# A change to a kernel

A Trainium2 kernel in raw Bass. Each change is traced through the code before it is run; then its result is given, and at the end why.

## The reference

~~~python
import numpy as np
import jax
import jax.numpy as jnp
def _softmax(x, axis=-1):
    return jax.nn.softmax(x, axis=axis)
def _gelu(x):
    return jax.nn.gelu(x, approximate=True)
def _silu(x):
    return jax.nn.silu(x)
def _sigmoid(x):
    return jax.nn.sigmoid(x)
def _layernorm(x, axis=-1, eps=1e-05):
    m = jnp.mean(x, axis=axis, keepdims=True)
    v = jnp.var(x, axis=axis, keepdims=True)
    return (x - m) / jnp.sqrt(v + eps)
def _scatter_add(tgt, idx, src, axis=0):
    return tgt.at[idx].add(src)
def _segment_sum(src, seg, n):
    return jax.ops.segment_sum(src, seg, n)
kernel_name = 'mk_adj_resnorm_d2_adj_r2_981c21'
def setup_inputs(seed: int=0):
    np.random.seed(seed)
    _w = jnp.asarray
    def _rec_inputs():
        import jax
        import jax.numpy as jnp
        _gk = jax.random.key(seed)
        x = -0.0002928 + 1 * jax.random.normal(jax.random.fold_in(_gk, 1), (4096, 256), jnp.float32)
        _a = jax.random.bernoulli(jax.random.fold_in(_gk, 2), 0.00195312, (4096, 4096))
        _a = jnp.logical_or(_a, jnp.eye(4096, dtype=bool))
        _af = _a.astype(jnp.float32)
        _af = _af * jax.random.uniform(jax.random.fold_in(_gk, 3), (4096, 4096), jnp.float32, 0.05, 1)
        adj = _af
        return (x, adj)
    x, adj = _rec_inputs()
    def _L0_gnn_setup():
        import jax, jax.numpy as jnp
        import numpy as np
        N_NODES = 4096
        DIM = 256
        key = jax.random.key(seed)
        k1, k2, k3, k4 = jax.random.split(key, 4)
        x = jax.random.normal(k1, (N_NODES, DIM), dtype=jnp.float32)
        adj = jax.random.uniform(k2, (N_NODES, N_NODES), dtype=jnp.float32)
        bound = 1.0 / np.sqrt(DIM)
        W = jax.random.uniform(k3, (DIM, DIM), minval=-bound, maxval=bound, dtype=jnp.float32)
        b = jax.random.uniform(k4, (DIM,), minval=-bound, maxval=bound, dtype=jnp.float32)
        return {'x': x, 'adj': adj, 'W': W, 'b': b}
    _L0_gnn_all = _L0_gnn_setup()
    _L0_gnn_in = {k: v for k, v in _L0_gnn_all.items() if k in ('W', 'b')}
    del _L0_gnn_all
    def _L1_gnn_setup():
        import jax, jax.numpy as jnp
        import numpy as np
        N = 4096
        D = 256
        key = jax.random.key(seed)
        ks = jax.random.split(key, 6)
        s = 1.0 / np.sqrt(D)
        return {'x': jax.random.normal(ks[0], (N, D), jnp.float32), 'spatial_encoding': jax.random.normal(ks[1], (N, N), jnp.float32), 'edge_encoding': jax.random.normal(ks[2], (N, N), jnp.float32), 'Wq': jax.random.normal(ks[3], (D, D), jnp.float32) * s, 'bq': jnp.zeros((D,), jnp.float32), 'Wk': jax.random.normal(ks[4], (D, D), jnp.float32) * s, 'bk': jnp.zeros((D,), jnp.float32), 'Wv': jax.random.normal(ks[5], (D, D), jnp.float32) * s, 'bv': jnp.zeros((D,), jnp.float32)}
    _L1_gnn_all = _L1_gnn_setup()
    _L1_gnn_in = {k: v for k, v in _L1_gnn_all.items() if k in ('Wq', 'bq', 'Wk', 'bk', 'Wv', 'bv')}
    del _L1_gnn_all
    return {'x': x, 'adj': adj, 'L0_gnn_W': _L0_gnn_in['W'], 'L0_gnn_b': _L0_gnn_in['b'], 'L1_gnn_Wq': _L1_gnn_in['Wq'], 'L1_gnn_bq': _L1_gnn_in['bq'], 'L1_gnn_Wk': _L1_gnn_in['Wk'], 'L1_gnn_bk': _L1_gnn_in['bk'], 'L1_gnn_Wv': _L1_gnn_in['Wv'], 'L1_gnn_bv': _L1_gnn_in['bv']}
def reference(x, adj, L0_gnn_W, L0_gnn_b, L1_gnn_Wq, L1_gnn_bq, L1_gnn_Wk, L1_gnn_bk, L1_gnn_Wv, L1_gnn_bv):
    import jax
    import jax.numpy as jnp
    def _L0_gnn_ref(x, adj, W, b):
        import jax, jax.numpy as jnp
        import numpy as np
        N_NODES = 4096
        DIM = 256
        agg = jnp.matmul(adj, x)
        out = jnp.matmul(agg, W.T) + b
        return jax.nn.relu(out)
    def _L1_gnn_ref(x, spatial_encoding, edge_encoding, Wq, bq, Wk, bk, Wv, bv):
        import jax, jax.numpy as jnp
        import numpy as np
        N = 4096
        D = 256
        q = x @ Wq.T + bq
        k = x @ Wk.T + bk
        v = x @ Wv.T + bv
        scale = 1.0 / jnp.sqrt(jnp.asarray(q.shape[-1], q.dtype))
        a = q @ k.T * scale + spatial_encoding + edge_encoding
        attn = jax.nn.softmax(a, axis=-1)
        return attn @ v
    x = _layernorm(x + _L0_gnn_ref(x, adj, L0_gnn_W, L0_gnn_b), axis=-1)
    x = _layernorm(x + _L1_gnn_ref(x, adj, adj, L1_gnn_Wq, L1_gnn_bq, L1_gnn_Wk, L1_gnn_bk, L1_gnn_Wv, L1_gnn_bv), axis=-1)
    return x
_drawn_inputs = setup_inputs
def setup_inputs(seed=0):
    import zlib
    import numpy as np
    out = dict(_drawn_inputs(seed))
    spreads = {'L1_gnn_bq': (0.0, 0.8), 'L1_gnn_bk': (0.0, 0.8), 'L1_gnn_bv': (0.0, 0.1)}
    factors = {}
    for name, (base, spread) in spreads.items():
        noise = np.random.default_rng([zlib.crc32(name.encode()), seed]).standard_normal(out[name].shape)
        drawn = base * np.exp(spread * noise) if base else spread * noise
        out[name] = jnp.asarray(drawn.astype(out[name].dtype))
    for name, factor in factors.items():
        out[name] = (out[name] * factor).astype(out[name].dtype)
    return out
~~~

## The kernel

This version passes the check below. Parts that the changes do not touch are left out, as marked.

~~~python
import concourse.bass as bass
from concourse import mybir
from contextlib import ExitStack
N, D, P = 4096, 256, 128
TILES = N // P
HALVES = D // P
BANK = 512
GROUPS = N // BANK
GT = BANK // P
AC = 4
ACW = N // AC
JA = ACW // P
SC = 4
SCW = N // SC
HC = N // BANK
S = 32
QUADS = P // S
QW = N // QUADS
PC = 4
CT = TILES // PC
EPS = 1e-5
HI, LO = 0, 1
RSQRT_MAGIC = 0x5F3759DF
NEWTON_STEPS = 3
F32 = mybir.dt.float32
F32R = mybir.dt.float32r
I32 = mybir.dt.int32
# ... lines 28 to 34 stand in the diff
    base = (nc.sbuf_base + 63) // 64 * 64
    KB = 1024
    R_RHS, R_K, R_SPLIT, R_Q, R_WORK, R_SMALL = (base + k * KB for k in (0, 64, 128, 144, 148, 196))
    def at(name, shape, dt, offset):
        return nc.alloc_sbuf_tensor_at(name, shape, dt, offset=offset)
    rhs_split = at("rhs_split", [P, TILES, 2, D], F32R, R_RHS)
# ... lines 41 to 50 left out
    q_stage = at("q_stage", [P, 2, 2, HALVES, BANK], F32R, R_WORK + 8 * KB)
    w_split = at("w_split", [P, 3, 2, HALVES, D], F32R, R_WORK + 24 * KB)
    b0_all = at("b0_all", [P, D], F32, R_WORK + 36 * KB)
    bv_all = at("bv_all", [P, D], F32, R_WORK + 37 * KB)
    x1b = at("x1b", [P, 2, D], F32, R_WORK + 38 * KB)
    scores = at("scores", [P, N], F32, R_WORK)
    dealt = at("dealt", [P, QUADS, QW], F32, R_WORK + 16 * KB)
# ... lines 58 to 60 left out
    def little(name, shape, dt=F32):
        words = 1
        for n in shape[1:]:
            words *= n
        t = at(name, shape, dt, small[0])
# ... lines 66 to 80 stand in the diff
    row_max = little("row_max", [P, 1])
    neg_max = little("neg_max", [P, 2, 1])
    row_sum_of = little("row_sum_of", [P, 2, SC])
    row_sum = little("row_sum", [P, 1])
    inv_sum = little("inv_sum", [P, 2, 1])
    with ExitStack() as ctx:
        def psum(name):
            return ctx.enter_context(nc.psum_tensor(name, [P, BANK], F32))
        def sem(name):
            return ctx.enter_context(nc.semaphore(name))
        s_pair = [ctx.enter_context(nc.psum_tensor(f"s_pair{i}", [P, 2, BANK], F32)) for i in range(2)]
        s_bank = [s_pair[i // 2][:, i % 2, :] for i in range(4)]
        t_bank = [psum(f"t_bank{i}") for i in range(2)]
        o_bank = [psum(f"o_bank{i}") for i in range(2)]
        w0_loaded = sem("w0_loaded")
        w_loaded = sem("w_loaded")
        const_loaded = sem("const_loaded")
# ... lines 98 to 110 left out
        a_ready = sem("a_ready")
        a_used = sem("a_used")
        agg_read = sem("agg_read")
# ... lines 114 to 120 stand in the diff
        g_loaded = [sem(f"g_loaded{i}") for i in range(2)]
        g_transposed = sem("g_transposed")
        g_hi = sem("g_hi")
# ... lines 124 to 129 stand in the diff
        q_loaded = [sem(f"q_loaded{i}") for i in range(2)]
        adj_loaded = [sem(f"adj_loaded{i}") for i in range(2)]
        p_dealt = [sem(f"p_dealt{i}") for i in range(QUADS)]
# ... lines 133 to 137 left out
        p_ready = sem("p_ready")
        pT_raw = sem("pT_raw")
# ... lines 140 to 150 stand in the diff
        ln_eps = sem("ln_eps")
# ... lines 152 to 157 stand in the diff
            engine.sem_inc(held[name], 1)
        block = ctx.enter_context(nc.Block())
        def by_quadrant(bank):
            return bank.rearrange("p (a n) -> p a n", a=QUADS)
        def k_nodes(i, slot, part, half):
            return (k_split[:, part, half, :].rearrange("p (a n) -> p a n", a=QUADS)
                    [:, :, bass.ds((2 * i + slot) * P, P)])
        @block.sync
        def _(sp):
            sp.dma_start(w_raw[:, 0], w0T).then_inc(w0_loaded, 16)
            def load_x0(i, slot, again):
                if again:
                    sp.wait_ge(x0_split, 2 * i + slot - 1)
                sp.dma_start(x0_raw[:, slot], xT[2 * i + slot]).then_inc(x0_loaded[slot], 16)
            load_x0(0, 0, False)
            load_x0(0, 1, False)
            for n, w in enumerate((wqT, wkT, wvT)):
                sp.dma_start(w_raw[:, n + 1], w).then_inc(w_loaded, 16)
            sp.dma_start(b0_all[:, :], b0.partition_broadcast(P)).then_inc(const_loaded, 16)
            sp.dma_start(bv_all[:, :], bv.partition_broadcast(P)).then_inc(const_loaded, 16)
# ... lines 178 to 183 stand in the diff
                sp.dma_start(resid[:, slot], x[slot]).then_inc(x_loaded[slot], 16)
            with sp.Fori(1, GROUPS // 2) as i:
                for slot in range(2):
                    load_x0(i, slot, True)
            def load_a(t):
                for c in range(AC):
                    sp.wait_ge(a_ready, AC * (t - 1) + c + 1)
                    sp.dma_start(a_raw[:, c], adjT[t][:, c]).then_inc(a_loaded[c], 16)
            load_a(1)
            with sp.Fori(1, TILES // 2) as i:
                for slot in range(2):
                    load_a(2 * i + slot)
                    sp.wait_ge(x_added, 2 * i + slot - 1)
                    sp.dma_start(resid[:, slot], x[2 * i + slot]).then_inc(x_loaded[slot], 16)
            sp.wait_ge(a_ready, AC * TILES)
            def load_group(i, slot, again):
                g = 2 * i + slot
                if again:
                    sp.wait_ge(g_transposed, HALVES * (g - 1))
                for s in range(2):
                    sp.wait_ge(x1_stored[s], 16 * GT // 2 * (g + 1))
# ... lines 205 to 211 left out
            def load_adj(t, c):
                sp.dma_start(adj_ring[:, c % 2], adj[t][:, bass.ds(c * SCW, SCW)]).then_inc(adj_loaded[c % 2], 16)
            load_adj(0, 0)
            load_adj(0, 1)
            for slot in range(2):
                sp.wait_ge(q_stored[slot], 16 * GT)
            for slot in range(2):
                sp.dma_start(q_tile[:, slot].bitcast(F32), q_dram[slot]).then_inc(q_loaded[slot], 16)
            sp.wait_ge(x_added, TILES)
            for slot in range(2):
                sp.wait_ge(x1b_stored[slot], 16 * TILES // 2)
            for slot in range(2):
                sp.dma_start(resid[:, slot], x1b_dram[slot]).then_inc(x1b_loaded[slot], 16)
                sp.wait_ge(q_stored[slot], 16 * GT * GROUPS // 2)
            def feed(i, slot, before, last):
                t = 2 * i + slot
                for c in (2, 3):
                    sp.wait_ge(s_ready, SC * t + c - 1)
                    load_adj(t, c)
                if not last:
                    if before >= 1:
                        sp.wait_ge(s_product, SC * t)
                        sp.dma_start(q_tile[:, 1 - slot].bitcast(F32), q_dram[t + 1]
                                     ).then_inc(q_loaded[1 - slot], 16)
                    for c in (0, 1):
                        sp.wait_ge(s_ready, SC * t + c + 3)
                        load_adj(t + 1, c)
                if before >= 2:
                    sp.wait_ge(o_read, t - 1)
                    sp.dma_start(resid[:, slot], x1b_dram[t]).then_inc(x1b_loaded[slot], 16)
                for a in range(QUADS):
# ... lines 243 to 251 stand in the diff
                feed(i, 0, 2, False)
                feed(i, 1, 2, False)
# ... lines 254 to 256 left out
        def _(pe):
# ... lines 258 to 285 left out
            def aggregate(t, slot, again):
                if again:
                    pe.wait_ge(agg_read, t - 1)
                for c in range(AC):
                    pe.wait_ge(a_ready, AC * t + c + 1)
                    for j in range(JA):
# ... lines 292 to 295 left out
                        done = pe.matmul(o_bank[slot][:, D:2 * D], a_split[:, slot, c, LO, cols],
                                         rhs_split[:, jt, HI, :], start=False, stop=(jt == TILES - 1))
                    done.then_inc(a_used, 1)
            aggregate(0, 0, False)
            aggregate(1, 1, False)
            with pe.Fori(1, TILES // 2) as i:
# ... lines 302 to 308 stand in the diff
                pe.wait_ge(g_loaded[slot], 16 * (i + 1))
                for h in range(HALVES):
                    if again:
                        pe.wait_ge(g_split, HALVES * (g - 1) + h + 1)
                    for k in range(GT):
# ... lines 314 to 316 left out
            def project_columns(i, slot, which, again):
                g = 2 * i + slot
                for half in range(HALVES):
                    r = 2 * which + half
                    if again:
                        pe.wait_ge(qkv_ready, 6 * (g - 1) + r + 1)
# ... lines 323 to 332 left out
            def project_v(i, slot, again):
                g = 2 * i + slot
                for pair in range(2):
                    r = 4 + pair
                    if again:
                        pe.wait_ge(qkv_ready, 6 * (g - 1) + r + 1)
                    elif pair == 0:
                        pe.wait_ge(agg_read, TILES)
                    project_rows(result_bank[r], slot, pair,
                                 lambda part, h: w_split[:, 2, part, h, :]).then_inc(qkv_product, 1)
            def qkv_group(i, slot, again, last):
                g = 2 * i + slot
                pe.wait_ge(g_split, HALVES * (g + 1))
# ... lines 346 to 358 left out
            def score(i, slot, again):
                t = 2 * i + slot
                pe.wait_ge(q_loaded[slot], 16 * (i + 1))
                for c in range(SC):
                    if again or c >= 2:
                        pe.wait_ge(s_ready, SC * t + c - 1)
                    for b in range(2):
                        cols = slice((2 * c + b) * BANK, (2 * c + b + 1) * BANK)
                        for h in range(HALVES):
                            done = three_passes(s_bank[2 * (c % 2) + b],
                                                lambda part: q_tile[:, slot, part, h, :],
# ... lines 370 to 375 stand in the diff
                for c in range(HC):
                    pe.wait_ge(pT_ready, HC * t + c + 1)
                    for k in range(GT):
                        jt = c * GT + k
                        pe.matmul(o_bank[slot][:, :], pT_split[:, c % 4, HI, k, :], rhs_split[:, jt, :, :],
                                  start=(jt == 0), stop=False)
                        done = pe.matmul(o_bank[slot][:, D:2 * D], pT_split[:, c % 4, LO, k, :],
                                         rhs_split[:, jt, HI, :], start=False, stop=(jt == TILES - 1))
                    done.then_inc(pv_done, 1)
# ... lines 385 to 401 stand in the diff
            act.wait_ge(w0_loaded, 16)
            act.activation(w0_split[:, HI], w_raw[:, 0], ACT.Copy).then_inc(w0_hi, 1)
            def y_group(i, slot, again):
# ... lines 405 to 408 left out
                act.activation(xT_split[:, slot, HI], x0_raw[:, slot], ACT.Copy).then_inc(x0_hi, 1)
            def y_rows(i, slot):
                for pair in range(2):
                    act.wait_ge(y_product, 2 * (2 * i + slot) + pair + 1)
                    act.activation(rhs_split[:, bass.ds(GT * (2 * i + slot) + 2 * pair, 2), HI, :],
                                   s_bank[2 * slot + pair].rearrange("p (k d) -> p k d", k=2),
                                   ACT.Copy).then_inc(y_hi, 1)
# ... lines 416 to 424 left out
            def a_tile(i, slot, again):
                t = 2 * i + slot
                for c in range(AC):
# ... lines 428 to 430 left out
                    act.activation(a_split[:, slot, c, HI], a_raw[:, c], ACT.Copy).then_inc(a_hi, 1)
# ... lines 432 to 434 left out
            for n in range(3):
                act.activation(w_split[:, n, HI], w_raw[:, n + 1], ACT.Copy).then_inc(w_hi, 1)
# ... lines 437 to 439 left out
            result_bank = s_bank + [o[:, :] for o in o_bank]
            def group_hi(i, slot, again):
                g = 2 * i + slot
                for h in range(HALVES):
                    act.wait_ge(g_transposed, HALVES * g + h + 1)
                    if again:
                        act.wait_ge(qkv_product, 6 * (g - 1))
                    act.activation(xT_split[:, slot, HI, h], t_bank[h][:, :], ACT.Copy).then_inc(g_hi, 1)
            def result_hi(i, slot, r, again):
                g = 2 * i + slot
                act.wait_ge(qkv_product, 6 * g + r + 1)
# ... lines 451 to 458 stand in the diff
                else:
                    act.activation(rhs_split[:, bass.ds(GT * g + 2 * (r - 4), 2), HI, :],
                                   result_bank[r].rearrange("p (k d) -> p k d", k=2),
                                   ACT.Copy).then_inc(qkv_hi, 1)
# ... lines 463 to 477 left out
            def exp(t, slot, c):
# ... lines 479 to 481 left out
                act.activation(s, s, ACT.Exp, bias=neg_max[:, slot, :], scale=2.0,
                               accum_out=row_sum_of[:, slot, c:c + 1]).then_inc(p_ready, 1)
            def pT_hi_part(t, c, again):
                act.wait_ge(pT_raw, PC * t + c // 2 + 1)
                if again or c >= 4:
                    act.wait_ge(pv_done, HC * t + c - 3)
                act.activation(pT_split[:, c % 4, HI], pT[:, c // 2 % 2, c % 2 * GT:(c % 2 + 1) * GT],
                               ACT.Copy).then_inc(pT_hi, 1)
            def step(t, slot, before, last):
                for c in range(4):
                    pT_hi_part(t, c, before >= 1)
                for c in range(SC):
                    if not last:
                        exp(t + 1, 1 - slot, c)
                    pT_hi_part(t, 4 + c, True)
# ... lines 497 to 499 left out
            step(1, 1, 1, False)
            with act.Fori(1, TILES // 2 - 1) as i:
                step(2 * i, 0, 2, False)
                step(2 * i + 1, 1, 2, False)
            step(TILES - 2, 0, 2, False)
# ... lines 505 to 533 stand in the diff
            lo_part(w0_split[:, LO], w_raw[:, 0], w0_split[:, HI]).then_inc(w0_ready, 1)
            def y_group(i, slot):
                dve.wait_ge(x0_hi, 2 * i + slot + 1)
                lo_part(xT_split[:, slot, LO], x0_raw[:, slot], xT_split[:, slot, HI]).then_inc(x0_split, 1)
            def y_rows(i, slot):
                for pair in range(2):
                    dve.wait_ge(y_hi, 2 * (2 * i + slot) + pair + 1)
                    rows = bass.ds(GT * (2 * i + slot) + 2 * pair, 2)
                    lo_part(rhs_split[:, rows, LO, :],
                            s_bank[2 * slot + pair].rearrange("p (k d) -> p k d", k=2),
                            rhs_split[:, rows, HI, :]).then_inc(y_ready, 1)
            y_group(0, 0)
            y_group(0, 1)
            with dve.Fori(1, GROUPS // 2) as i:
                y_rows(i - 1, 0)
                y_group(i, 0)
                y_rows(i - 1, 1)
                y_group(i, 1)
# ... lines 552 to 558 stand in the diff
                for c in range(AC):
                    dve.wait_ge(a_hi, AC * t + c + 1)
# ... lines 561 to 581 stand in the diff
                dve.wait_ge(w_hi, n + 1)
                lo_part(w_split[:, n, LO], w_raw[:, n + 1], w_split[:, n, HI]).then_inc(w_ready, 1)
# ... lines 584 to 593 left out
            result_bank = s_bank + [o[:, :] for o in o_bank]
            def group_lo(i, slot):
                g = 2 * i + slot
                for h in range(HALVES):
                    dve.wait_ge(g_hi, HALVES * g + h + 1)
                    lo_part(xT_split[:, slot, LO, h], t_bank[h][:, :], xT_split[:, slot, HI, h]).then_inc(g_split, 1)
# ... lines 600 to 611 stand in the diff
                    lo_part(rhs_split[:, rows, LO, :], result_bank[r].rearrange("p (k d) -> p k d", k=2),
                            rhs_split[:, rows, HI, :]).then_inc(qkv_ready, 1)
# ... lines 614 to 626 left out
            qkv_group(GROUPS // 2 - 1, 1, True)
            def add_adj(i, slot, c, again):
# ... lines 629 to 635 stand in the diff
                                         in1=adj_ring[:, c % 2, :],
                                         scale=1.0, scalar=-3.0e38, op0=ALU.add, op1=ALU.max,
                                         accum_out=row_max_of[:, c:c + 1]).then_inc(s_ready, 1)
            def whole_max(t, slot):
                dve.wait_ge(s_ready, SC * (t + 1))
                dve.tensor_reduce(row_max[:, :], row_max_of[:, :], AX_X, ALU.max).then_inc(max_found, 1)
                dve.wait_ge(max_found, t + 1)
                dve.tensor_scalar(neg_max[:, slot, :], row_max[:, :], -2.0, None, ALU.mult).then_inc(max_ready, 1)
            def transpose_p(t, c, again):
                if again or c >= 2:
# ... lines 646 to 652 stand in the diff
            def pT_lo(t, c):
                dve.wait_ge(pT_hi, HC * t + c + 1)
# ... lines 655 to 680 stand in the diff
                for c in range(PC):
                    transpose_p(t, c, before >= 1)
# ... lines 683 to 707 stand in the diff
                add_adj(0, 0, c, False)
# ... lines 709 to 731 stand in the diff
                pool.dma_start(x1b_dram[t], x1b[:, slot, :]).then_inc(x1b_stored[slot], 16)
            keep_x1(0, 0, False)
            keep_x1(0, 1, False)
            with pool.Fori(1, TILES // 2) as i:
                keep_x1(i, 0, True)
                keep_x1(i, 1, True)
            with pool.Fori(0, GROUPS // 2) as i:
                for slot in range(2):
                    g = 2 * i + slot
                    hold(pool, "gpsimd", qkv_ready, 6 * g + HALVES)
                    for k in range(GT):
# ... lines 743 to 753 stand in the diff
    import numpy as np
    import concourse.bacc as bacc
    from concourse.bass_utils import run_bass_kernel_spmd
# ... lines 757 to 762 stand in the diff
        return np.ascontiguousarray(np.asarray(w).T.reshape(HALVES, P, D).transpose(1, 0, 2))
    def column(b):
        return np.ascontiguousarray(np.asarray(b).reshape(HALVES, P).T)
    arrays = {
        "xT": np.ascontiguousarray(x.reshape(GROUPS, BANK, HALVES, P).transpose(0, 3, 2, 1)),
# ... lines 768 to 774 stand in the diff
        "wvT": features_first(L1_gnn_Wv),
        "b0": np.ascontiguousarray(L0_gnn_b),
        "bq": column(L1_gnn_bq),
# ... lines 778 to 783 stand in the diff
            for name, a in arrays.items()]
    out = nc.dram_tensor("out", (TILES, P, D), F32, kind="ExternalOutput").ap()
    two_layers(nc, *args, out)
    r = run_bass_kernel_spmd(nc, [{f"in_{name}": a for name, a in arrays.items()}], core_ids=[0])
    return np.ascontiguousarray(r.results[0]["out"].reshape(TILES, QUADS, S, D).transpose(1, 0, 2, 3)).reshape(N, D)
~~~

## The check

Each version is built for the chip and then run in the instruction-level simulator with its race detector on. The run must end, and the outputs must be finite and agree with the reference within bounds. A version can fail by a data race, a semaphore race, a deadlock, NaN or inf, wrong values, a read of memory that it has not written, or a refusal by the build. The simulator fills memory that was never written with NaN and refuses most reads of bytes that still belong to an earlier tile.

## Change 1, to the kernel above

~~~diff
--- before.py
+++ after.py
@@ -28,7 +28,7 @@
 ALU = mybir.AluOpType
 ACT = mybir.ActivationFunctionType
 AX_X = mybir.AxisListType.X
-def two_layers(nc, xT, x, adjT, adj, w0T, wqT, wkT, wvT, b0, bq, bk, bv, eye, out):
+def two_layers(nc, xT, x, adjT, adj, w0T, wqT, wkT, wvT, b0, bq, bk, bv, eye, reorder, out):
     q_dram = nc.dram_tensor("q_scratch", (TILES, P, 2, HALVES, P), F32, kind="Internal").ap()
     x1_dram = nc.dram_tensor("x1_scratch", (TILES, P, D), F32, kind="Internal").ap()
     x1b_dram = nc.dram_tensor("x1_bv_scratch", (TILES, P, D), F32, kind="Internal").ap()
@@ -66,15 +66,19 @@
         small[0] += (4 * words + 31) // 32 * 32
         return t
     ident = little("ident", [P, P])
+    to_tile = little("to_tile", [P, P])
     resid = little("resid", [P, 2, D])
-    acc = little("acc", [P, D])
+    acc = little("acc", [P, 2, D])
+    q_raw = little("q_raw", [P, HALVES, BANK])
     normed = little("normed", [P, 2, D])
     bq_raw = little("bq_raw", [P, HALVES])
     bq_col = little("bq_col", [P, HALVES])
     bk_col = little("bk_col", [P, HALVES])
     stats = little("stats", [P, 6])
-    mean_var = little("mean_var", [P, 2])
-    var_eps = little("var_eps", [P, 1])
+    mean_var = little("mean_var", [P, 2, 2])
+    var_eps = little("var_eps", [P, 2, 1])
+    half_bits = little("half_bits", [P, 1])
+    guess = little("guess", [P, 2, 1])
     newton_a = little("newton_a", [P, 1])
     rstd = little("rstd", [P, 1])
     row_max_of = little("row_max_of", [P, SC])
@@ -114,7 +118,6 @@
         agg_biased = sem("agg_biased")
         x_loaded = [sem(f"x_loaded{i}") for i in range(2)]
         x_added = sem("x_added")
-        x1_ready = sem("x1_ready")
         x1b_ready = sem("x1b_ready")
         x1_stored = [sem(f"x1_stored{i}") for i in range(2)]
         x1b_stored = [sem(f"x1b_stored{i}") for i in range(2)]
@@ -124,6 +127,7 @@
         g_split = sem("g_split")
         g_used = sem("g_used")
         qkv_product = sem("qkv_product")
+        q_biased = sem("q_biased")
         qkv_hi = sem("qkv_hi")
         qkv_ready = sem("qkv_ready")
         q_stored = [sem(f"q_stored{i}") for i in range(2)]
@@ -140,11 +144,11 @@
         pT_hi = sem("pT_hi")
         pT_ready = sem("pT_ready")
         pv_done = sem("pv_done")
+        sum_moved = sem("sum_moved")
         sum_found = sem("sum_found")
         sum_inverted = sem("sum_inverted")
         o_half = sem("o_half")
         o_read = sem("o_read")
-        out_ready = sem("out_ready")
         out_stored = [sem(f"out_stored{i}") for i in range(2)]
         ln_stats = sem("ln_stats")
         ln_mean = sem("ln_mean")
@@ -152,6 +156,7 @@
         ln_shifted = sem("ln_shifted")
         ln_seed = sem("ln_seed")
         ln_newton = sem("ln_newton")
+        ln_done = sem("ln_done")
         held = {name: sem(f"held_{name}") for name in ("vector", "gpsimd")}
         def hold(engine, name, semaphore, value):
             engine.wait_ge(semaphore, value)
@@ -178,6 +183,7 @@
             sp.dma_start(bq_raw[:, :], bq).then_inc(const_loaded, 16)
             sp.dma_start(bk_col[:, :], bk).then_inc(const_loaded, 16)
             sp.dma_start(ident[:, :], eye).then_inc(const_loaded, 16)
+            sp.dma_start(to_tile[:, :], reorder).then_inc(const_loaded, 16)
             for c in range(AC):
                 sp.dma_start(a_raw[:, c], adjT[0][:, c]).then_inc(a_loaded[c], 16)
             for slot in range(2):
@@ -243,9 +249,7 @@
                     if a == 0 and before >= 1:
                         sp.wait_ge(pT_raw, PC * t)
                     sp.wait_ge(p_ready, SC * t + a + 1)
-                    for q in range(QUADS):
-                        sp.dma_start(dealt[a * S:(a + 1) * S, q, :],
-                                     scores[q * S:(q + 1) * S, a * QW:(a + 1) * QW]).then_inc(p_dealt[a], 16)
+                    sp.dma_start(dealt[a * S:(a + 1) * S], scores[:, a * QW:(a + 1) * QW]).then_inc(p_dealt[a], 16)
             feed(0, 0, 0, False)
             feed(0, 1, 1, False)
             with sp.Fori(1, TILES // 2 - 1) as i:
@@ -302,7 +306,7 @@
                 aggregate(2 * i, 0, True)
                 aggregate(2 * i + 1, 1, True)
             result_bank = s_bank + [o[:, :] for o in o_bank]
-            pe.wait_ge(const_loaded, 80)
+            pe.wait_ge(const_loaded, 96)
             pe.wait_ge(w_ready, 3)
             def transpose_group(i, slot, again):
                 g = 2 * i + slot
@@ -370,6 +374,12 @@
                                                 lambda part: k_split[:, part, h, cols],
                                                 h == 0, h == HALVES - 1)
                     done.then_inc(s_product, 1)
+            def move_sums(t, slot, again):
+                pe.wait_ge(p_ready, SC * (t + 1))
+                if again:
+                    pe.wait_ge(sum_found, t - 1)
+                pe.matmul(t_bank[slot][:, 0:SC], to_tile[:, :], row_sum_of[:, slot, :],
+                          start=True, stop=True).then_inc(sum_moved, 1)
             def attend(t, slot, again):
                 if again:
                     pe.wait_ge(o_read, t - 1)
@@ -385,17 +395,22 @@
             pe.wait_ge(qkv_ready, 6 * (GROUPS - 1) + 4)
             score(0, 0, False)
             score(0, 1, True)
+            move_sums(0, 0, False)
             pe.wait_ge(qkv_ready, 6 * GROUPS)
             attend(0, 0, False)
             score(1, 0, True)
+            move_sums(1, 1, False)
             attend(1, 1, False)
+            def step(i, slot):
+                t = 2 * i + slot
+                move_sums(t, slot, True)
+                score(i + slot, 1 - slot, True)
+                attend(t, slot, True)
             with pe.Fori(1, TILES // 2 - 1) as i:
-                score(i, 1, True)
-                attend(2 * i, 0, True)
-                score(i + 1, 0, True)
-                attend(2 * i + 1, 1, True)
-            score(TILES // 2 - 1, 1, True)
-            attend(TILES - 2, 0, True)
+                step(i, 0)
+                step(i, 1)
+            step(TILES // 2 - 1, 0)
+            move_sums(TILES - 1, 1, True)
             attend(TILES - 1, 1, True)
         @block.scalar
         def _(act):
@@ -451,8 +466,11 @@
                 if r < 2:
                     if again:
                         act.wait_ge(q_stored[slot], 16 * GT * i)
-                    act.activation(q_stage[:, slot, HI, r], result_bank[r], ACT.Identity,
-                                   bias=bq_col[:, r:r + 1]).then_inc(qkv_hi, 1)
+                    act.activation(q_raw[:, r, :].rearrange("p (w i s) -> p w s i", w=GT, s=QUADS),
+                                   result_bank[r].rearrange("p (w s i) -> p w s i", w=GT, s=QUADS),
+                                   ACT.Identity, bias=bq_col[:, r:r + 1]).then_inc(q_biased, 1)
+                    act.wait_ge(q_biased, HALVES * g + r + 1)
+                    act.activation(q_stage[:, slot, HI, r], q_raw[:, r, :], ACT.Copy).then_inc(qkv_hi, 1)
                 elif r < 4:
                     act.activation(k_nodes(i, slot, HI, r - 2), by_quadrant(result_bank[r]), ACT.Identity,
                                    bias=bk_col[:, r - 2:r - 1]).then_inc(qkv_hi, 1)
@@ -505,29 +523,20 @@
             step(TILES - 1, 1, 2, True)
         @block.vector
         def _(dve):
-            def layer_norm(n, write):
-                dve.bn_stats(stats[:, :], acc[:, :]).then_inc(ln_stats, 1)
+            def norm_stats(n, slot, again):
+                dve.bn_stats(stats[:, :], acc[:, slot, :]).then_inc(ln_stats, 1)
+                if again:
+                    dve.wait_ge(ln_done, n - 1)
                 hold(dve, "vector", ln_stats, n + 1)
-                dve.bn_aggr(mean_var[:, :], stats[:, :]).then_inc(ln_mean, 1)
+                dve.bn_aggr(mean_var[:, slot, :], stats[:, :]).then_inc(ln_mean, 1)
                 dve.wait_ge(ln_mean, n + 1)
-                dve.tensor_scalar(var_eps[:, :], mean_var[:, 1:2], EPS, None, ALU.add).then_inc(ln_eps, 1)
+                dve.tensor_scalar(var_eps[:, slot, :], mean_var[:, slot, 1:2], EPS, None, ALU.add).then_inc(ln_eps, 1)
                 dve.wait_ge(ln_eps, n + 1)
-                dve.tensor_scalar(newton_a[:, :].bitcast(I32), var_eps[:, :].bitcast(I32), 1, None,
+                dve.tensor_scalar(half_bits[:, :].bitcast(I32), var_eps[:, slot, :].bitcast(I32), 1, None,
                                   ALU.logical_shift_right).then_inc(ln_shifted, 1)
                 dve.wait_ge(ln_shifted, n + 1)
-                dve.tensor_scalar(rstd[:, :].bitcast(I32), newton_a[:, :].bitcast(I32), -1.0,
+                dve.tensor_scalar(guess[:, slot, :].bitcast(I32), half_bits[:, :].bitcast(I32), -1.0,
                                   float(RSQRT_MAGIC), ALU.mult, ALU.add).then_inc(ln_seed, 1)
-                dve.wait_ge(ln_seed, n + 1)
-                for k in range(NEWTON_STEPS):
-                    before = 3 * NEWTON_STEPS * n + 3 * k
-                    dve.scalar_tensor_tensor(out=newton_a[:, :], in0=rstd[:, :], scalar=rstd[:, :],
-                                             in1=var_eps[:, :], op0=ALU.mult, op1=ALU.mult).then_inc(ln_newton, 1)
-                    dve.wait_ge(ln_newton, before + 1)
-                    dve.tensor_scalar(newton_a[:, :], newton_a[:, :], -0.5, 1.5, ALU.mult, ALU.add).then_inc(ln_newton, 1)
-                    dve.wait_ge(ln_newton, before + 2)
-                    dve.tensor_tensor(rstd[:, :], rstd[:, :], newton_a[:, :], ALU.mult).then_inc(ln_newton, 1)
-                    dve.wait_ge(ln_newton, before + 3)
-                return dve.tensor_scalar(write, acc[:, :], mean_var[:, 0:1], rstd[:, :], ALU.subtract, ALU.mult)
             def lo_part(out, whole, hi):
                 return dve.tensor_tensor(out, whole, hi.bitcast(F32), ALU.subtract)
             dve.wait_ge(w0_hi, 1)
@@ -552,7 +561,7 @@
             y_rows(GROUPS // 2 - 1, 0)
             y_rows(GROUPS // 2 - 1, 1)
             scale = 0.5 * D ** -0.5
-            dve.wait_ge(const_loaded, 80)
+            dve.wait_ge(const_loaded, 96)
             dve.tensor_scalar(bq_col[:, :], bq_raw[:, :], scale, None, ALU.mult)
             dve.tensor_scalar(w_raw[:, 1], w_raw[:, 1], scale, None, ALU.mult).then_inc(wq_scaled, 1)
             def a_tile(t, slot):
@@ -561,21 +570,20 @@
                     lo_part(a_split[:, slot, c, LO], a_raw[:, c], a_split[:, slot, c, HI]).then_inc(a_ready, 1)
             def first_layer(i, slot, again):
                 t = 2 * i + slot
-                if again or slot == 1:
-                    dve.wait_ge(x1_ready, t)
+                if again:
+                    dve.wait_ge(ln_done, t - 1)
                 dve.wait_ge(a_used, AC * (t + 1))
-                dve.tensor_tensor(acc[:, :], o_bank[slot][:, D:2 * D], b0_all[:, :], ALU.add).then_inc(agg_biased, 1)
+                dve.tensor_tensor(acc[:, slot, :], o_bank[slot][:, D:2 * D], b0_all[:, :], ALU.add
+                                  ).then_inc(agg_biased, 1)
                 dve.wait_ge(agg_biased, t + 1)
-                dve.tensor_tensor(acc[:, :], o_bank[slot][:, 0:D], acc[:, :], ALU.add).then_inc(agg_read, 1)
+                dve.tensor_tensor(acc[:, slot, :], o_bank[slot][:, 0:D], acc[:, slot, :], ALU.add
+                                  ).then_inc(agg_read, 1)
                 dve.wait_ge(agg_read, t + 1)
                 dve.wait_ge(x_loaded[slot], 16 * (i + 1))
-                dve.scalar_tensor_tensor(out=acc[:, :], in0=acc[:, :], scalar=0.0, in1=resid[:, slot, :],
-                                         op0=ALU.max, op1=ALU.add).then_inc(x_added, 1)
+                dve.scalar_tensor_tensor(out=acc[:, slot, :], in0=acc[:, slot, :], scalar=0.0,
+                                         in1=resid[:, slot, :], op0=ALU.max, op1=ALU.add).then_inc(x_added, 1)
                 dve.wait_ge(x_added, t + 1)
-                if again:
-                    dve.wait_ge(x1_stored[slot], 16 * i)
-                    dve.wait_ge(x1b_ready, t - 1)
-                layer_norm(t, normed[:, slot, :]).then_inc(x1_ready, 1)
+                norm_stats(t, slot, again)
             a_tile(0, 0)
             a_tile(1, 1)
             for n in range(3):
@@ -600,12 +608,12 @@
             def result_lo(i, slot, r):
                 g = 2 * i + slot
                 dve.wait_ge(qkv_hi, 6 * g + r + 1)
-                if r < 4:
-                    hi, lo, bias = (
-                        (q_stage[:, slot, HI, r], q_stage[:, slot, LO, r], bq_col[:, r:r + 1]) if r < 2 else
-                        (k_nodes(i, slot, HI, r - 2), k_nodes(i, slot, LO, r - 2), bk_col[:, r - 2:r - 1]))
-                    whole = result_bank[r] if r < 2 else by_quadrant(result_bank[r])
-                    dve.scalar_tensor_tensor(out=lo, in0=whole, scalar=bias, in1=hi.bitcast(F32),
+                if r < 2:
+                    lo_part(q_stage[:, slot, LO, r], q_raw[:, r, :], q_stage[:, slot, HI, r]).then_inc(qkv_ready, 1)
+                elif r < 4:
+                    dve.scalar_tensor_tensor(out=k_nodes(i, slot, LO, r - 2), in0=by_quadrant(result_bank[r]),
+                                             scalar=bk_col[:, r - 2:r - 1],
+                                             in1=k_nodes(i, slot, HI, r - 2).bitcast(F32),
                                              op0=ALU.add, op1=ALU.subtract).then_inc(qkv_ready, 1)
                 else:
                     rows = bass.ds(GT * g + 2 * (r - 4), 2)
@@ -629,7 +637,7 @@
                 t = 2 * i + slot
                 dve.wait_ge(adj_loaded[c % 2], 32 * t + 16 * (c // 2 + 1))
                 if again:
-                    dve.wait_ge(p_dealt[c], 16 * QUADS * t)
+                    dve.wait_ge(p_dealt[c], 16 * t)
                 hold(dve, "vector", s_product, SC * t + c + 1)
                 dve.tensor_tensor_reduce(out=scores[:, c * SCW:(c + 1) * SCW],
                                          in0=s_pair[c % 2].rearrange("p b n -> p (b n)"),
@@ -646,7 +654,7 @@
                     dve.wait_ge(pT_ready, HC * t + 2 * c - 2)
                 if c == 0:
                     for a in range(QUADS):
-                        dve.wait_ge(p_dealt[a], 16 * QUADS * (t + 1))
+                        dve.wait_ge(p_dealt[a], 16 * (t + 1))
                 dve.transpose(pT[:, c % 2].rearrange("p w (q i) -> p q w i", q=QUADS),
                               dealt[:, :, c * CT * S:(c + 1) * CT * S].rearrange("p q (w i) -> p q w i", i=S)
                               ).then_inc(pT_raw, 1)
@@ -655,26 +663,25 @@
                 lo_part(pT_split[:, c % 4, LO], pT[:, c // 2 % 2, c % 2 * GT:(c % 2 + 1) * GT],
                         pT_split[:, c % 4, HI]).then_inc(pT_ready, 1)
             def invert_sum(t, slot):
-                dve.tensor_reduce(row_sum[:, :], row_sum_of[:, slot, :], AX_X, ALU.add).then_inc(sum_found, 1)
+                dve.wait_ge(sum_moved, t + 1)
+                dve.tensor_reduce(row_sum[:, :], t_bank[slot][:, 0:SC], AX_X, ALU.add).then_inc(sum_found, 1)
                 dve.wait_ge(sum_found, t + 1)
                 dve.reciprocal(inv_sum[:, slot, :], row_sum[:, :]).then_inc(sum_inverted, 1)
-            def residual(i, slot, again):
-                t = 2 * i + slot
-                if again:
-                    dve.wait_ge(out_ready, t)
+            def residual(i, slot):
+                t = 2 * i + slot
                 dve.wait_ge(sum_inverted, t + 1)
+                dve.wait_ge(ln_done, TILES + t - 1)
                 dve.wait_ge(pv_done, HC * (t + 1))
                 dve.wait_ge(x1b_loaded[slot], 16 * (i + 1))
-                dve.scalar_tensor_tensor(out=acc[:, :], in0=o_bank[slot][:, D:2 * D], scalar=inv_sum[:, slot, :],
-                                         in1=resid[:, slot, :], op0=ALU.mult, op1=ALU.add).then_inc(o_half, 1)
+                dve.scalar_tensor_tensor(out=acc[:, slot, :], in0=o_bank[slot][:, D:2 * D],
+                                         scalar=inv_sum[:, slot, :], in1=resid[:, slot, :],
+                                         op0=ALU.mult, op1=ALU.add).then_inc(o_half, 1)
                 dve.wait_ge(o_half, t + 1)
-                dve.scalar_tensor_tensor(out=acc[:, :], in0=o_bank[slot][:, 0:D], scalar=inv_sum[:, slot, :],
-                                         in1=acc[:, :], op0=ALU.mult, op1=ALU.add).then_inc(o_read, 1)
+                dve.scalar_tensor_tensor(out=acc[:, slot, :], in0=o_bank[slot][:, 0:D],
+                                         scalar=inv_sum[:, slot, :], in1=acc[:, slot, :],
+                                         op0=ALU.mult, op1=ALU.add).then_inc(o_read, 1)
                 dve.wait_ge(o_read, t + 1)
-            def second_norm(i, slot, again):
-                if again:
-                    dve.wait_ge(out_stored[slot], 16 * i)
-                layer_norm(TILES + 2 * i + slot, normed[:, slot, :]).then_inc(out_ready, 1)
+                norm_stats(TILES + t, slot, True)
             def step(i, slot, before, last):
                 t = 2 * i + slot
                 behind, ahead = (i - 1 + slot, 1 - slot), (i + slot, 1 - slot)
@@ -683,25 +690,18 @@
                     if c < 2:
                         pT_lo(t, 2 * c)
                         pT_lo(t, 2 * c + 1)
-                    if c == 2:
-                        invert_sum(t, slot)
                     if not last:
                         add_adj(*ahead, c, True)
                 if not last:
                     whole_max(t + 1, 1 - slot)
+                invert_sum(t, slot)
+                pT_lo(t, 4)
                 if before >= 1:
-                    residual(*behind, before >= 2)
-                pT_lo(t, 4)
-                pT_lo(t, 5)
-                if before >= 1:
-                    second_norm(*behind, before >= 3)
-                pT_lo(t, 6)
-                pT_lo(t, 7)
+                    residual(*behind)
+                for c in range(5, HC):
+                    pT_lo(t, c)
             for slot in range(2):
                 dve.wait_ge(q_stored[slot], 16 * GT * GROUPS // 2)
-                dve.wait_ge(x1_stored[slot], 16 * TILES // 2)
-            dve.wait_ge(x1b_ready, TILES)
-            dve.wait_ge(x1_ready, TILES)
             for slot in range(2):
                 dve.wait_ge(x1b_stored[slot], 16 * TILES // 2)
             for c in range(SC):
@@ -709,23 +709,42 @@
             whole_max(0, 0)
             step(0, 0, 0, False)
             step(0, 1, 1, False)
-            step(1, 0, 2, False)
-            step(1, 1, 3, False)
-            with dve.Fori(2, TILES // 2 - 1) as i:
-                step(i, 0, 3, False)
-                step(i, 1, 3, False)
-            step(TILES // 2 - 1, 0, 3, False)
-            step(TILES // 2 - 1, 1, 3, True)
-            residual(TILES // 2 - 1, 1, True)
-            second_norm(TILES // 2 - 1, 1, True)
+            with dve.Fori(1, TILES // 2 - 1) as i:
+                step(i, 0, 2, False)
+                step(i, 1, 2, False)
+            step(TILES // 2 - 1, 0, 2, False)
+            step(TILES // 2 - 1, 1, 2, True)
+            residual(TILES // 2 - 1, 1)
         @block.gpsimd
         def _(pool):
-            pool.wait_ge(const_loaded, 80)
+            pool.wait_ge(const_loaded, 96)
+            def normalise(n, slot):
+                hold(pool, "gpsimd", ln_seed, n + 1)
+                r = guess[:, slot, :]
+                for k in range(NEWTON_STEPS):
+                    before = 4 * NEWTON_STEPS * n + 4 * k
+                    pool.tensor_tensor(newton_a[:, :], r, r, ALU.mult).then_inc(ln_newton, 1)
+                    pool.wait_ge(ln_newton, before + 1)
+                    pool.tensor_tensor(newton_a[:, :], newton_a[:, :], var_eps[:, slot, :], ALU.mult
+                                       ).then_inc(ln_newton, 1)
+                    hold(pool, "gpsimd", ln_newton, before + 2)
+                    pool.tensor_scalar(newton_a[:, :], newton_a[:, :], -0.5, 1.5, ALU.mult, ALU.add
+                                       ).then_inc(ln_newton, 1)
+                    pool.wait_ge(ln_newton, before + 3)
+                    pool.tensor_tensor(rstd[:, :], r, newton_a[:, :], ALU.mult).then_inc(ln_newton, 1)
+                    r = rstd[:, :]
+                    if k < NEWTON_STEPS - 1:
+                        pool.wait_ge(ln_newton, before + 4)
+                hold(pool, "gpsimd", ln_newton, 4 * NEWTON_STEPS * (n + 1))
+                pool.tensor_scalar(normed[:, slot, :], acc[:, slot, :], mean_var[:, slot, 0:1], rstd[:, :],
+                                   ALU.subtract, ALU.mult).then_inc(ln_done, 1)
             def keep_x1(i, slot, again):
                 t = 2 * i + slot
-                pool.wait_ge(x1_ready, t + 1)
-                if again:
+                if again:
+                    pool.wait_ge(x1_stored[slot], 16 * i)
                     pool.wait_ge(x1b_stored[slot], 16 * i)
+                normalise(t, slot)
+                pool.wait_ge(ln_done, t + 1)
                 pool.tensor_tensor(x1b[:, slot, :], normed[:, slot, :], bv_all[:, :], ALU.add).then_inc(x1b_ready, 1)
                 pool.dma_start(x1_dram[t], normed[:, slot, :]).then_inc(x1_stored[slot], 16)
                 hold(pool, "gpsimd", x1b_ready, t + 1)
@@ -743,11 +762,20 @@
                         pool.dma_start(q_dram[GT * g + k].rearrange("p s h n -> p (s h) n"),
                                        q_stage[:, slot].bitcast(F32).rearrange("p s h n -> p (s h) n")[:, :, k * P:(k + 1) * P]
                                        ).then_inc(q_stored[slot], 16)
-            with pool.Fori(0, TILES // 2) as i:
-                for slot in range(2):
-                    t = 2 * i + slot
-                    hold(pool, "gpsimd", out_ready, t + 1)
-                    pool.dma_start(out[t], normed[:, slot, :]).then_inc(out_stored[slot], 16)
+            for slot in range(2):
+                pool.wait_ge(x1_stored[slot], 16 * TILES // 2)
+            def finish(i, slot, again):
+                t = 2 * i + slot
+                if again:
+                    pool.wait_ge(out_stored[slot], 16 * i)
+                normalise(TILES + t, slot)
+                hold(pool, "gpsimd", ln_done, TILES + t + 1)
+                pool.dma_start(out[t], normed[:, slot, :]).then_inc(out_stored[slot], 16)
+            finish(0, 0, False)
+            finish(0, 1, False)
+            with pool.Fori(1, TILES // 2) as i:
+                finish(i, 0, True)
+                finish(i, 1, True)
             for slot in range(2):
                 pool.wait_ge(out_stored[slot], 16 * TILES // 2)
 def kernel(x, adj, L0_gnn_W, L0_gnn_b, L1_gnn_Wq, L1_gnn_bq, L1_gnn_Wk, L1_gnn_bk, L1_gnn_Wv, L1_gnn_bv):
@@ -757,6 +785,8 @@
     def tile_order(a):
         a = np.asarray(a)
         return a.reshape(QUADS, TILES, S, -1).transpose(1, 0, 2, 3).reshape(a.shape)
+    def score_order(a):
+        return a.reshape(TILES, QUADS, S, -1).transpose(0, 2, 1, 3).reshape(a.shape)
     x, adj = tile_order(x), tile_order(adj)
     adj_tiled = tile_order(adj.T).T
     def features_first(w):
@@ -768,7 +798,7 @@
         "x": np.ascontiguousarray(x.reshape(TILES, P, D)),
         "adjT": np.ascontiguousarray(
             adj_tiled.reshape(TILES, P, AC, JA, P).transpose(0, 4, 2, 3, 1)).reshape(TILES, P, AC, ACW),
-        "adj": np.ascontiguousarray(adj.reshape(TILES, P, N)),
+        "adj": np.ascontiguousarray(score_order(adj)).reshape(TILES, P, N),
         "w0T": features_first(L0_gnn_W),
         "wqT": features_first(L1_gnn_Wq),
         "wkT": features_first(L1_gnn_Wk),
@@ -778,6 +808,7 @@
         "bk": column(L1_gnn_bk),
         "bv": np.ascontiguousarray(L1_gnn_bv),
         "eye": np.eye(P, dtype=np.float32),
+        "reorder": score_order(np.tile(np.eye(P, dtype=np.float32), (TILES, 1)))[:P].copy(),
     }
     nc = bacc.Bacc("TRN2", target_bir_lowering=False, num_devices=1)
     args = [nc.dram_tensor(f"in_{name}", a.shape, mybir.dt.from_np(a.dtype), kind="ExternalInput").ap()
~~~

### Trace

1. The hunks, in the diff's order.
- New input `reorder`.
- Small tiles: `to_tile`, `q_raw`, `half_bits` and `guess` are new; `acc`, `mean_var` and `var_eps` gain a slot axis.
- Semaphores: `q_biased`, `sum_moved` and `ln_done` come in; `x1_ready` and `out_ready` go.
- SP: a sixth constant DMA; one deal DMA per quadrant instead of four.
- PE: `const_loaded` 96; `move_sums` writes `t_bank[slot][:, 0:SC]`; main loop rearranged.
- ACT: q is biased into `q_raw` with permuted columns, then copied to `q_stage` HI.
- DVE: `norm_stats` replaces `layer_norm`; q's low part comes from `q_raw`; `p_dealt` thresholds drop to 16 per tile; `invert_sum` reads PSUM; `step` is reordered; some tail waits go.
- Pool: Newton steps, normalise and output.
- Host: `score_order` on adj, and `reorder`.

2. Space. `little` rounds to 32 bytes. ident 512, to_tile 512, resid 2048, acc 2048, q_raw 4096 and normed 2048 make 11264. The sixteen remaining tiles take 32 each, 512 (`row_sum_of` is exactly 32). The total is 11776. From offset 196 KiB (200704) that ends at 212480 past `base`, against about 208 KiB: a few hundred bytes remain. The initial `small[0]` is left out; R_SMALL is its natural start. With the 16 KiB scratch taken as lying below `base`, the end is about 229000 of 229376. It fits, barely.

3. Permutation. `q_raw` is viewed `p (w i s) -> p w s i`, so row s*32+i of a tile goes to column i*4+s, which becomes the score partition. Adj's `score_order` transposes (QUADS, S) to (S, QUADS): the same i*4+s. The deal sends `scores[:, a*QW:...]`, [128,1024], to `dealt[a*S:(a+1)*S]`, [32,4,1024]; walked in order, partition i*4+s lands at partition a*32+i, quadrant s. The old code put score row q*32+i there, so the meaning is kept. Does the differing shape matter? Both sides have 131072 elements, partitions sit in dim 0 on each, and the Trainium skill's DMA page describes source and destination each having its own slowest dimension, with the engine count dividing both (16 divides 32 and 128). Nothing printed refuses it.

4. Row sums. They are in score order and must return to tile order. The matmul gives out[m] = sum over p of to_tile[p,m]*sum[p]. Row i*4+s of `reorder` is identity row s*32+i, so out[s*32+i] = sum[i*4+s]. Correct direction. The dict places `reorder` after `eye`, as the signature does. The bytes arrive under `const_loaded`: six DMAs, 96, and PE, DVE and Pool all wait for 96.

5. `t_bank` reuse. `move_sums(0)` waits p_ready 4. Those exponentials follow DVE's scores, issued after all `group_lo` reads, so the old bank users are finished. For t=2, `sum_found >= 1` means tile 0's reduce has read slot 0; for t=31, 30 covers tile 29. `invert_sum` waits sum_moved t+1. There is no unordered PE/DVE pair on a bank.

6. Could ACT overwrite `row_sum_of[slot]` for t+2 before PE reads tile t? The opening of `exp` is left out, but its bias `neg_max` comes from `whole_max(t+2)`, run in DVE step t+1, after step t's `invert_sum(t)` waited for `sum_moved`. The exponential needs that maximum, so the order holds.

7. Deadlock in the new PE order: move_sums(t), score(t+1), attend(t). move_sums(2) needs exp(2,0..3), interleaved on ACT with pT_hi(1,4..6), whose last wait is pv_done 8+3 = 11 from attend(1), already ahead on PE. attend(1) needs pT_lo(1,4..7), which follow invert_sum(1) in DVE; that needs sum_moved 2, issued before attend(1). DVE's add_adj(2) needs score(2), which precedes move_sums(1). residual(0), placed after pT_lo(1,4), needs pv_done 8, from attend(0). At the start, move_sums(0) needs only p_ready 4, and score(0,1) needs s_ready up to 6, served by add_adj(1,0..1), which need the deal of tile 0. At the end: move_sums(30), score(31), attend(30), move_sums(31), attend(31); exp(31) needs pT_hi(30,6), fed by attend(30). No cycle.

8. SP. feed(t) waits o_read t-1 before dealing t; residual(t-2) is in DVE step t-1, which of the deals waits only on earlier ones, and the adj chunks 2 and 3 of tile t that it needs are loaded by feed(t) ahead of that wait. p_dealt rises 16 per tile, so `16*t` for scores reuse and `16*(t+1)` before the transpose are exact.

9. `q_raw` reuse: may ACT write group g+1 while DVE reads group g? `result_hi` waits qkv_product 6g+r+1, and `project_columns` issues that only after qkv_ready 6(g-1)+r+1, which DVE's `lo_part` raises after reading `q_raw`. ACT's own read-after-write has q_biased 2g+r+1: group 0 gives 1, 2; group 7 gives 15, 16. Closed.

10. Layer norm across engines. Pool waits ln_seed n+1; before that DVE waited on x_added or o_read, ln_mean and ln_eps, so acc, mean_var and var_eps are complete. DVE reuses slot state after ln_done n-1, meaning normalise n-2 is finished: n=2 waits 1, n=32 waits 31, n=63 waits 62. `acc` is written earlier than `norm_stats`, but `first_layer` waits t-1 and `residual` waits TILES+t-1 first. `half_bits` is single: the next shift follows the previous seed on DVE, behind later DVE instructions whose semaphores were waited on; the Trainium skill gives DVE's queue as strict FIFO.

11. Newton on Pool: four increments per step, 12 per norm; thresholds 12n+4k+1, +2, +3, +4 match, and the last hold is 12(n+1). r*r*var, then -0.5x+1.5, times r is the old iteration; the first takes `guess`, later ones `rstd`. All operands are in SBUF, so the ban on PSUM for Pool is met. `rstd` reuse waits ln_done in both `keep_x1` and `finish`.

12. Removed tail waits. DVE no longer writes `normed`; Pool does, and waits x1_stored 256 on each slot before `finish`, then out_stored 16*i. x1b_stored 256 stays on DVE before the work-area reuse and covers Pool's bias adds, since each store follows its add. `x1_ready` and `out_ready` have no printed user left. `keep_x1` waits both stores before rewriting.

13. Weighing. No fault is found. The tight points are the space margin of a few hundred bytes and the unequal-shape deal. The riskiest new access is PE's read of `row_sum_of` against ACT's next write, closed by `dve.wait_ge(sum_moved, t + 1)` ahead of the later `whole_max`. The forecast is a pass.

Verdict before the run: it passes the check (chance of passing: 83 in 100).

### Result

The version passed the check.

## Why change 1 passed

A near version gave wrong values:

~~~text
output 0 (4096, 256): relative error 6.741e-02 (under 2e-2 is asked for); farthest at (2293, 154): 1.4188488721847534 for -0.1522843986749649
~~~

From that version to this one (the hunks that bear on the fault; 5 others are left out):

~~~diff
--- before.py
+++ after.py
@@ -67,4 +67,5 @@
         return t
     ident = little("ident", [P, P])
+    to_tile = little("to_tile", [P, P])
     resid = little("resid", [P, 2, D])
     acc = little("acc", [P, 2, D])
@@ -182,4 +184,5 @@
             sp.dma_start(bk_col[:, :], bk).then_inc(const_loaded, 16)
             sp.dma_start(ident[:, :], eye).then_inc(const_loaded, 16)
+            sp.dma_start(to_tile[:, :], reorder).then_inc(const_loaded, 16)
             for c in range(AC):
                 sp.dma_start(a_raw[:, c], adjT[0][:, c]).then_inc(a_loaded[c], 16)
@@ -372,4 +375,10 @@
                                                 h == 0, h == HALVES - 1)
                     done.then_inc(s_product, 1)
+            def move_sums(t, slot, again):
+                pe.wait_ge(p_ready, SC * (t + 1))
+                if again:
+                    pe.wait_ge(sum_found, t - 1)
+                pe.matmul(t_bank[slot][:, 0:SC], to_tile[:, :], row_sum_of[:, slot, :],
+                          start=True, stop=True).then_inc(sum_moved, 1)
             def attend(t, slot, again):
                 if again:
@@ -387,15 +396,20 @@
             score(0, 0, False)
             score(0, 1, True)
+            move_sums(0, 0, False)
             pe.wait_ge(qkv_ready, 6 * GROUPS)
             attend(0, 0, False)
             score(1, 0, True)
+            move_sums(1, 1, False)
             attend(1, 1, False)
+            def step(i, slot):
+                t = 2 * i + slot
+                move_sums(t, slot, True)
+                score(i + slot, 1 - slot, True)
+                attend(t, slot, True)
             with pe.Fori(1, TILES // 2 - 1) as i:
-                score(i, 1, True)
-                attend(2 * i, 0, True)
-                score(i + 1, 0, True)
-                attend(2 * i + 1, 1, True)
-            score(TILES // 2 - 1, 1, True)
-            attend(TILES - 2, 0, True)
+                step(i, 0)
+                step(i, 1)
+            step(TILES // 2 - 1, 0)
+            move_sums(TILES - 1, 1, True)
             attend(TILES - 1, 1, True)
         @block.scalar
@@ -650,5 +664,6 @@
                         pT_split[:, c % 4, HI]).then_inc(pT_ready, 1)
             def invert_sum(t, slot):
-                dve.tensor_reduce(row_sum[:, :], row_sum_of[:, slot, :], AX_X, ALU.add).then_inc(sum_found, 1)
+                dve.wait_ge(sum_moved, t + 1)
+                dve.tensor_reduce(row_sum[:, :], t_bank[slot][:, 0:SC], AX_X, ALU.add).then_inc(sum_found, 1)
                 dve.wait_ge(sum_found, t + 1)
                 dve.reciprocal(inv_sum[:, slot, :], row_sum[:, :]).then_inc(sum_inverted, 1)
@@ -676,10 +691,9 @@
                         pT_lo(t, 2 * c)
                         pT_lo(t, 2 * c + 1)
-                    if c == 2:
-                        invert_sum(t, slot)
                     if not last:
                         add_adj(*ahead, c, True)
                 if not last:
                     whole_max(t + 1, 1 - slot)
+                invert_sum(t, slot)
                 pT_lo(t, 4)
                 if before >= 1:
@@ -795,4 +809,5 @@
         "bv": np.ascontiguousarray(L1_gnn_bv),
         "eye": np.eye(P, dtype=np.float32),
+        "reorder": score_order(np.tile(np.eye(P, dtype=np.float32), (TILES, 1)))[:P].copy(),
     }
     nc = bacc.Bacc("TRN2", target_bir_lowering=False, num_devices=1)
~~~

The exposed place is the row order of the softmax denominator. Scores now stand in score order: row `s*32+i` of a tile sits on partition `i*4+s`. `accum_out=row_sum_of[:, slot, c:c + 1]` therefore leaves its sums in that order. The deal and the transpose bring the probabilities back to tile order, so `o_bank` rows are in tile order. `inv_sum` is applied per partition to `o_bank`, so it must be in tile order too.

The matmul in `move_sums` does this: `to_tile` row `i*4+s` is identity row `s*32+i`, so the output on partition `s*32+i` is the sum from partition `i*4+s`. `invert_sum` then reads `t_bank[slot][:, 0:SC]`.

The near version reduced `row_sum_of[:, slot, :]` directly. Only partitions whose two indices agree got their own sum, and the others divided by another row's. That is finite and ordered, and it fits the message: relative error 6.741e-02, no race or NaN. The message names no row mapping; the tie comes from the differing lines. The deciding rule is in the code: a per-partition scalar must share its operand's row order. Before this change four DMAs per quadrant dealt rows from scores already in tile order, so no reorder was needed.

The trace in hindsight. Step 4 decided it, with step 3 giving the mapping: "out[s*32+i] = sum[i*4+s]" is the very thing the near version lacked. The recount agrees: 11264 + 512 = 11776 bytes, ending at 212480; 12 `ln_newton` increments per norm; `x1_stored` 256 per slot; `pv_done` 11 for `pT_hi(1,6)`.

Step 2 rests on a guessed `small[0]` and scratch position. Step 6 rests on the left-out opening of `exp`. Step 9 assumes that the left-out calls set `again` from group 1. Step 7 leans on left-out `act` steps.

The pass settles, for the build and simulator, that the space fits, that the deal with unequal shapes keeps its meaning, and that the new order ends. A chip was not run.

To carry over. When a change permutes the rows in which per-partition statistics are accumulated, follow each statistic to the instruction that applies it and check that both operands are in the same row order there, with one concrete index through any permutation matmul.
